# A change to a kernel

A Trainium2 kernel in raw Bass. Each change is traced through the code before it is run; then its result is given, and at the end why.

## The inputs

From the reference program:

~~~python
kernel_name = 'mk_gps_d2_gnn_r16_65ac3d'
~~~

The reference program's inputs, by name, type and shape:

~~~text
x: float32 [1250, 768]
src: int32 [21250]
dst: int32 [21250]
L0_gnn_W1: float32 [768, 768]
L0_gnn_a_src1: float32 [4, 192]
L0_gnn_a_dst1: float32 [4, 192]
L0_gnn_b1: float32 [768]
L0_gnn_W2: float32 [768, 768]
L0_gnn_a_src2: float32 [4, 192]
L0_gnn_a_dst2: float32 [4, 192]
L0_gnn_b2: float32 [768]
L0_mix_qkv_w: float32 [2304, 768]
L0_mix_qkv_b: float32 [2304]
L0_mix_proj_w: float32 [768, 768]
L0_mix_proj_b: float32 [768]
L0_mix_rf: float32 [256, 96]
L0_ffn_router_w: float32 [4, 768]
L0_ffn_router_b: float32 [4]
L0_ffn_w1: float32 [4, 768, 1536]
L0_ffn_b1: float32 [4, 1536]
L0_ffn_w2: float32 [4, 1536, 768]
L0_ffn_b2: float32 [4, 768]
L0_ffn_ln_g: float32 [768]
L0_ffn_ln_b: float32 [768]
L1_gnn_W1: float32 [768, 768]
L1_gnn_att_src1: float32 [768]
L1_gnn_att_dst1: float32 [768]
L1_gnn_b1: float32 [768]
L1_gnn_W2: float32 [768, 768]
L1_gnn_att_src2: float32 [768]
L1_gnn_att_dst2: float32 [768]
L1_gnn_b2: float32 [768]
L1_mix_Wq: float32 [768, 768]
L1_mix_bq: float32 [768]
L1_mix_Wk: float32 [768, 768]
L1_mix_bk: float32 [768]
L1_mix_Wv: float32 [768, 768]
L1_mix_bv: float32 [768]
L1_mix_Wo: float32 [768, 768]
L1_mix_bo: float32 [768]
L1_ffn_router_w: float32 [8, 768]
L1_ffn_w1: float32 [8, 128, 768]
L1_ffn_w2: float32 [8, 768, 128]
~~~

## The kernel

This version passes the check below. Parts that the changes do not touch are left out, as marked.

~~~python
import concourse.bass as bass
from concourse import mybir
from contextlib import ExitStack
F32 = mybir.dt.float32
BF16 = mybir.dt.bfloat16
U16 = mybir.dt.uint16
I32 = mybir.dt.int32
U32 = mybir.dt.uint32
ALU = mybir.AluOpType
ACT = mybir.ActivationFunctionType
AX = mybir.AxisListType.X
N, D = 1250, 768
T, NT = 125, 10
# ... lines 14 to 16 left out
KEYG = 4
# ... lines 18 to 30 left out
H0, C0 = 4, 192
# ... lines 32 to 40 left out
def front(layer):
    if layer > 1:
        seq = [("h", (t, 0)) for t in range(NT)] + [("asrow", 0)]
        for t in range(NT):
            seq.append(("h", (t, 1)))
            seq += {3: [("rows", 0), ("step", 0)], 7: [("step", 1)]}.get(t, [])
        return seq
    if layer == 0:
# ... lines 49 to 66 stand in the diff
    def turned(stage, groups=range(3)):
        A.extend(("tr", stage, g, k) for g in groups for k in range(KD))
    def gat(layer):
        heads = H0 if layer < 2 else 1
        def rows(h):
            A.extend(("p", layer, h, i, q) for i in range(2) for q in range(3))
        for what, i in front(layer):
            if what == "h":
                A.append(("h", layer) + i)
            elif what in ("s", "turned_s"):
                A.append((what, i))
            elif what == "asrow":
                A.extend(("asrow", layer, i, q) for q in range(3))
            elif what == "rows":
                rows(i)
        if heads > 1:
            A.append(("pt", layer))
            V.extend(("acc", layer, h, b) for h in range(heads) for b in range(5))
        elif layer == 2:
            for g in range(5):
                V.extend((("acc", 2, g, 0), ("sum", g), ("acc", 2, g, 1), ("acc", 2, g, 2)))
        else:
            V.extend(("acc", layer, g, i) for g in range(5) for i in range(4))
    V.append(("keyt",))
    turned("ln0", range(5))
    for half in range(2):
        for t in range(NT):
            V.append(("v", t, half))
    def qk(b):
        for i, x in enumerate("kq"):
            for c in range(3):
                V.append((x, b, c))
    qk(0)
    for h in range(MH):
        A.extend(("pk", h, i) for i in range(5))
        A.extend(("pq", h, m, c) for m in range(2) for c in range(3))
        V.append(("kv", h))
        if h in BLOCK_AFTER:
# ... lines 105 to 121 stand in the diff
    for g in range(3):
        for k in range(KD):
            (A, V)[k % 2].append(("tr", "lnf", g, k))
    V.append(("logits",))
    for u in range(11):
        if u < 10:
            A.extend(("f1", u, i) for i in range(6))
        if u > 0:
            V.extend(("f2", u - 1, i) for i in range(4))
    turned("ln1", (0,))
    A.extend(("q1", m, 0) for m in range(KD))
    turned("ln1", (1, 2))
    A.extend(("q1", m, c) for c in (1, 2) for m in range(KD))
    V.extend(("k1", p, i) for p in range(5) for i in "bca")
    V.extend(("v1", t, half) for t in range(2) for half in range(2))
    V.extend(("v1", p, i) for p in range(1, 5) for i in "bca")
    V.extend(("kv1", i) for i in range(2))
    V.extend(("n1", t, i) for t in range(NT) for i in range(2))
    turned("mix1")
    V.extend(("proj1", t, half) for t in range(NT) for half in range(2))
# ... lines 142 to 144 left out
    A.extend(("g1", 0, i) for i in range(4))
    turned("lng", (2,))
    V.extend(("router", c) for c in range(3))
    V.append(("router_turned",))
    A.extend(("g1", 1, i) for i in range(4))
    V.append(("imp",))
    for c in range(6):
        if 1 < c < 5:
            A.extend(("g1", c, i) for i in range(4))
        if c == 0:
            V.append(("gates_turned",))
            V.extend(("gb", 0, i) for i in range(4))
        if c > 0:
            V.extend(("g2", c - 1, i) for i in (range(4) if c == 1 else "bca"))
    return V, A
def gps_kernel(nc, w, out):
    V_LIST, A_LIST = plan()
    V_AT = {name: i for i, name in enumerate(V_LIST)}
    A_AT = {name: i for i, name in enumerate(A_LIST)}
    counts = [nc.dram_tensor(f"count_matrix{i}", [CNT, 1], U16).ap() for i in range(2)]
# ... lines 165 to 170 stand in the diff
    XMID0, X1, X2, XMID1, X3 = range(5)
    ctx = ExitStack()
    with ctx:
        def sem(name):
            return ctx.enter_context(nc.semaphore(name))
        ARENA = 53200
        arena = ctx.enter_context(nc.sbuf_tensor("arena", [128, ARENA], F32))
# ... lines 178 to 180 left out
        def mem(at, *shape):
            n = 1
            for s in shape:
                n *= s
            assert at + n <= ARENA, (at, shape)
            v = arena[:, at:at + n]
            if len(shape) == 1:
                return v
            names = "abcd"[:len(shape)]
            return v.rearrange(f"p ({' '.join(names)}) -> p {' '.join(names)}",
                               **{k: s for k, s in zip(names[1:], shape[1:])})
        XT_AT, B_AT, C_AT, D_AT = 0, 7500, 15260, 22940
        W_AT = D_AT + 6250
        F_AT = W_AT + KD * (D + 8)
        ROW_AT = ARENA - 6 * D
        K_AT = ROW_AT - 952
        XT = mem(XT_AT, KD, N)
# ... lines 198 to 203 left out
        ROW = [mem(ROW_AT + i * D, D) for i in range(6)]
        used = [K_AT]
        def small(*shape):
# ... lines 207 to 211 left out
            assert used[0] <= ROW_AT
            return mem(at, *shape) if shape else None
        IDENT = small(128)
# ... lines 215 to 221 left out
        ASC, ADC = SC2[:, 0], SC2[:, 1]
# ... lines 223 to 238 left out
        CO = small(16)
        IS = small(2, 4)
        B1C = small(2, HM)
        RW0 = small(KD, 4)
        RZ2 = small(2, 3, 2)
        BC = [small(KD) for _ in range(2)]
# ... lines 245 to 250 stand in the diff
        AT = mem(B_AT, KD, N)
        QK_AT = F_AT
        QKW = [mem(QK_AT + i * 1536, 2, KD, 128) for i in range(2)]
        QT, KT, SQ1, SQ2 = (mem(QK_AT + 3072 + i * N, N) for i in range(4))
        SQ3 = ROW[1][:, 0:500]
        PQ = mem(QK_AT + 8072, 2, N)
# ... lines 257 to 275 left out
        KEY_ROWS = [mem(edges_at, KEYG * T), in_d(KEYG * T)]
# ... lines 277 to 282 left out
        CS = [mem(F_AT + 4608, N), mem(F_AT + 4608 + N, N), mem(C_AT + 6250, N)]
        COUNTS = [arena[:, at:at + N].bitcast(U16).rearrange("p (a b) -> p a b", a=2)
                  for at in (F_AT + 7108, ROW_AT + N, ROW_AT + 2 * N)]
        SLOT_M = [mem(F_AT + 8358 + i * D, D) for i in range(2)]
        ZERO = in_d(N)
        QT3, KT3 = ZERO, in_d(N)
# ... lines 289 to 292 left out
        ET4 = [mem(F_AT + i * N, N) for i in range(4)]
        ET1 = [mem(F_AT + i * 2500, NT, 250) for i in range(2)]
        E2_AT = F_AT + 5000
        E24 = [mem(E2_AT + i * N, N) for i in range(2)]
        E21 = mem(E2_AT, NT, 250)
        SUMS = [arena[:, ROW_AT + (2 + i) * D:ROW_AT + (3 + i) * D].bitcast(BF16)[:, 0:N] for i in range(2)]
        PROW_0 = [[mem(F_AT + 7500, N), mem(B_AT + 6360, N)], [mem(B_AT + 3860 + i * N, N) for i in range(2)]]
        SCT = mem(F_AT, N)
        PROW_1 = [[mem(F_AT + 7500 + (2 * s + i) * N, N) for i in range(2)] for s in range(2)]
        PROWS = [PROW_0, PROW_1, PROW_1, PROW_1]
        ASROW_0 = [mem(C_AT + 6250, N), mem(ROW_AT, N)]
        ASROW_1 = [mem(F_AT + 12500, N), mem(F_AT + 3750, N)]
        ASROWS = [ASROW_0, ASROW_1, ASROW_1, ASROW_1]
        TURNED = [mem(C_AT + 6250, 2, 250), mem(C_AT + 6750, 2, 250), mem(F_AT + 11536, 2, 250)]
        WSUM = [ROW[3][:, i * 250:(i + 1) * 250] for i in range(2)]
# ... lines 308 to 328 left out
        QT1 = mem(D_AT, KD, N)
# ... lines 330 to 336 left out
        XS = [mem(D_AT + KD * N + i * 1500, 4, 3, T) for i in range(2)]
        assert D_AT + KD * N + 3000 <= F_AT
# ... lines 339 to 362 left out
        LGT = mem(B_AT, N)
        GATE_ROWS = mem(B_AT + N, T)
        GATE_B = [mem(at, 2, E1, T) for at in (B_AT + 1400, B_AT + 3400, B_AT + 5400, C_AT)]
        v_filled, a_filled = sem("v_filled"), sem("a_filled")
        v_drained, a_drained = sem("v_drained"), sem("a_drained")
# ... lines 368 to 384 left out
        mask_saved = sem("mask_saved")
        max_done = sem("maxima_made")
        b1_loaded, lt8_made = sem("b1_loaded"), sem("lt8_made")
        neg_loaded, ct_loaded = [sem(f"neg_loaded{i}") for i in range(5)], sem("ct_loaded")
        norm_row_made = sem("norm_row_made")
        wa_made, wa_kept = sem("score_weights_made"), sem("score_weights_kept")
        gw_loaded = [sem(f"gat_weight_loaded{i}") for i in range(4)]
# ... lines 392 to 397 stand in the diff
        et_made, et_used = sem("weights_made"), sem("weights_used")
        et_summed, xt_made = sem("weights_summed"), sem("next_input_made")
        y_loaded = [sem(f"tiles_loaded{i}") for i in range(5)]
        y_stored = [sem(f"tiles_stored{i}") for i in range(5)]
        pooled, routed, gate_exp = sem("pooled"), sem("experts_chosen"), sem("gate_exp")
        idx_made = sem("expert_index_made")
        rw_loaded = sem("router_loaded")
# ... lines 405 to 426 left out
        def _(pe):
            count = {"V": 0, "A": 0}
            def fill(ring, name):
                at, banks, drained = (V_AT, BANKS_V, v_drained) if ring == "V" else (A_AT, BANKS_A, a_drained)
                i = at[name]
                assert i == count[ring], (name, i, count[ring])
                count[ring] += 1
                if i >= len(banks):
                    pe.wait_ge(drained, i - len(banks) + 1)
                return banks[i % len(banks)]
            def ring_of(stage, k):
                return "V" if stage == "lnf" and k % 2 else "A"
            def mm(o, lhsT, rhs, start, stop, share=False):
                return pe.matmul(o, lhsT, rhs, start=start, stop=stop, skip_group_check=share)
            def turn(stage, source, ready, groups=range(3), table=TG):
                for g in groups:
                    t0, n = table[g]
                    for k in range(KD):
                        ready(t0 + n - 1)
                        ring = ring_of(stage, k)
                        b = fill(ring, ("tr", stage, g, k))
                        for i in range(n):
                            last = pe.transpose(b[:, i * T:(i + 1) * T], source[0:T, t0 + i, k * 128:(k + 1) * 128],
                                                IDENT[0:T, 0:T])
                        last.then_inc(v_filled if ring == "V" else a_filled, 1)
            def turned(stage, g=2):
                pe.wait_ge(a_drained, A_AT[("tr", stage, g, KD - 1)] + 1)
            def natural_product(ring, name, weight, n, xt, blocks=KD, n0=0, tile=0):
                b = fill(ring, name)
# ... lines 456 to 458 left out
                last.then_inc(v_filled if ring == "V" else a_filled, 1)
# ... lines 460 to 466 left out
            b = fill("V", ("keyt",))
            pe.transpose(b[0:T, 0:128], KEYT[:, 0, :], IDENT)
            pe.transpose(b[0:T, 128:EC], KEYT[0:EC - 128, 1, :], IDENT[0:EC - 128, 0:EC - 128]).then_inc(v_filled, 1)
# ... lines 470 to 476 left out
            def qk(blk):
                pe.wait_ge(qkw_loaded[blk % 2], 48 * (blk // 2 + 1))
                for i, x in ((1, "k"), (0, "q")):
                    for c, (n0, n) in enumerate(CH):
                        b = fill("V", (x, blk, c))
# ... lines 482 to 487 left out
            for h in range(MH):
# ... lines 489 to 491 left out
                for i in range(5):
                    b = fill("A", ("pk", h, i))
# ... lines 494 to 496 left out
                    last.then_inc(a_filled, 1)
                pe.wait_ge(folded, 6 * blk + 6)
                for m in range(2):
                    for c, (n0, n) in enumerate(CH):
                        b = fill("A", ("pq", h, m, c))
                        mm(b[:, 0:n], RFT[:, m * 128:(m + 1) * 128], qt[:, n0:n0 + n],
                           True, True).then_inc(a_filled, 1)
                pe.wait_ge(a_drained, A_AT[("pk", h, 4)] + 1)
                pe.wait_ge(v_ones, 1)
                pe.wait_ge(v_drained, V_AT[("v", NT - 1, 1)] + 1)
                b = fill("V", ("kv", h))
# ... lines 508 to 514 left out
                pe.wait_ge(a_drained, A_AT[("pq", h, 1, 2)] + 1)
                pe.wait_ge(v_drained, V_AT[("kv", h)] + 1)
                for i in range(2):
                    b = fill("V", ("num", h, i))
# ... lines 519 to 527 left out
            def mask(j):
                pe.wait_ge(count_summed, j + 1)
                for g, (t0, n) in enumerate(TG):
                    b = fill("V", ("mask", j, g))
                    for i in range(n):
                        last = pe.transpose(b[0:T, i * T:(i + 1) * T], CS[j % 3][0:T, (t0 + i) * T:(t0 + i + 1) * T],
                                            IDENT[0:T, 0:T])
                    last.then_inc(v_filled, 1)
            def column_rows(name, col):
                for q, (t0, n) in enumerate(TG):
                    b = fill("A", name + (q,))
                    for i in range(n):
                        last = pe.transpose(b[:, i * T:(i + 1) * T], col[0:T, t0 + i:t0 + i + 1].to_broadcast([T, 128]),
                                            IDENT[0:T, 0:T])
                    last.then_inc(a_filled, 1)
            pe.wait_ge(wa_made, 1)
            pe.wait_ge(h_ones, 1)
# ... lines 545 to 560 stand in the diff
                scores = 2 * heads
                beside = scores if layer != 1 else 0
                pe.wait_ge(wa_made, layer + 1)
                pe.wait_ge(h_ones, (2, 3, 4, 4)[layer])
                for what, i in front(layer):
                    if what == "asrow":
                        pe.wait_ge(as_made, layer + 1)
                        column_rows(("asrow", layer, i), ASC[:, i, :])
                    elif what == "h":
# ... lines 570 to 572 left out
                        natural_product("A", ("h", layer) + i, weight, HALF + beside * (1 - half), XT,
                                        n0=half * HALF + (scores if half else scores - beside), tile=t)
                    elif what == "s":
                        n0, n = CH[i]
                        b = fill("A", ("s", i))
                        for k in range(KD):
                            last = mm(b[0:2 * H0, 0:n], WS8[:, k, 0:2 * H0], XT[:, k, n0:n0 + n], k == 0, k == KD - 1)
                        last.then_inc(a_filled, 1)
                    elif what == "turned_s":
                        pe.wait_ge(a_drained, A_AT[("s", 2)] + 1)
                        b = fill("A", ("turned_s", 0))
                        for t in range(NT):
                            last = pe.transpose(b[0:T, t * 2 * H0:(t + 1) * 2 * H0], SCT[0:2 * H0, t * T:(t + 1) * T],
                                                IDENT[0:2 * H0, 0:2 * H0])
                        last.then_inc(a_filled, 1)
                    elif what == "rows":
                        rows(layer, i)
            def turned_columns(layer):
                pe.wait_ge(p_made, (layer + 1) * H0)
                b = fill("A", ("pt", layer))
                n = (H0 - 1) * NT
                for i, col in enumerate((P1C, P2C)):
                    last = pe.transpose(b[0:n, i * T:(i + 1) * T], col[0:T, 1:H0, :].rearrange("p a b -> p (a b)"),
                                        IDENT[0:T, 0:T])
                last.then_inc(a_filled, 1)
            def gat4(layer):
                gat_front(layer)
                turned_columns(layer)
                pe.wait_ge(a_drained, A_AT[("h", layer, NT - 1, 1)] + 1)
                for h in range(H0):
                    banks = [None] * 5
                    for j in range(NT):
                        n = (layer * H0 + h) * NT + j
                        pe.wait_ge(et_made, n + 1)
                        for t in range(NT):
                            if j == 0 and t % 2 == 0:
                                banks[t // 2] = fill("V", ("acc", layer, h, t // 2))
# ... lines 610 to 616 left out
            def rows(layer, h, parts=range(2)):
                pe.wait_ge(p_made, (0, H0, 2 * H0, 2 * H0 + 1)[layer] + h + 1)
                for i in parts:
                    column_rows(("p", layer, h, i), (P1C, P2C)[i][:, h, :])
            def gat1_turned():
                gat_front(2)
                pe.wait_ge(a_drained, A_AT[("h", 2, NT - 1, 1)] + 1)
                for g in range(5):
                    pe.wait_ge(et_made, 80 + g + 1)
                    for i in range(3):
                        b = fill("V", ("acc", 2, g, i))
# ... lines 628 to 633 left out
                        if i == 0:
                            pe.wait_ge(et_summed, g + 1)
                            b = fill("V", ("sum", g))
                            mm(b[:, 0:250], ONES[0:T, 0:1].to_broadcast([T, 128]), WSUM[g % 2][0:T],
                               True, True).then_inc(v_filled, 1)
            def gat1(layer):
                gat_front(layer)
                pe.wait_ge(a_drained, A_AT[("h", layer, NT - 1, 1)] + 1)
                for g in range(5):
                    pe.wait_ge(et_made, 80 + (layer - 2) * 5 + g + 1)
                    for tt in range(2):
                        for p in range(2):
                            b = fill("V", ("acc", layer, g, 2 * tt + p))
# ... lines 647 to 658 left out
            b = fill("V", ("logits",))
            mm(b[:, 0:4], ONES[:, 0:1].to_broadcast([128, 128]), POOLC[:, 0:4], True, True).then_inc(v_filled, 1)
            for u in range(11):
                if u < 10:
                    e, c = divmod(u, 5)
                    for i in range(6):
                        if c == 0:
                            pe.wait_ge(f1_first[i] if e == 0 else f1_loaded[e], 16)
                        b = fill("A", ("f1", u, i))
# ... lines 668 to 674 left out
                        last.then_inc(a_filled, 1)
# ... lines 676 to 686 left out
            def q1(c):
                n0, n = CH[c]
                for m in range(KD):
# ... lines 690 to 692 left out
                    last.then_inc(a_filled, 1)
# ... lines 694 to 763 left out
            def up1(c, parts=range(4)):
                pe.wait_ge(gw1_loaded, 16)
                for i in parts:
# ... lines 767 to 772 left out
                    last.then_inc(a_filled, 1)
# ... lines 774 to 814 left out
            for t in range(NT):
                last = pe.transpose(b[0:T, t * E1:(t + 1) * E1], LGT[0:E1, t * T:(t + 1) * T], IDENT[0:E1, 0:E1])
# ... lines 817 to 819 left out
            b = fill("V", ("imp",))
            for t in range(NT):
                last = mm(b[:, 0:E1], ONES[0:T, 0:1].to_broadcast([T, 128]), PR[0:T, t, :], t == 0, t == NT - 1)
            last.then_inc(v_filled, 1)
            up1(1, (3,))
            for c in range(6):
                if 1 < c < 5:
                    up1(c)
                if c == 0:
                    pe.wait_ge(gates_made, 1)
                    b = fill("V", ("gates_turned",))
                    pe.transpose(b[0:NT * E1, 0:T], GG[0:T].rearrange("p a b -> p (a b)"),
                                 IDENT[0:T, 0:T]).then_inc(v_filled, 1)
                    for i in range(4):
                        b = fill("V", ("gb", 0, i))
                        for j in range(2):
                            e = 2 * i + j
                            for tt in range(2):
                                last = pe.transpose(b[:, j * 250 + tt * T:j * 250 + (tt + 1) * T],
                                                    GG[0:T, tt, e:e + 1].to_broadcast([T, 128]), IDENT[0:T, 0:T])
                        last.then_inc(v_filled, 1)
                if c > 0:
# ... lines 842 to 849 left out
                    for i in range(4):
                        tt, half = divmod(i, 2)
                        b = fill("V", ("g2", c - 1, i))
# ... lines 853 to 856 left out
            assert count == {"V": len(V_LIST), "A": len(A_LIST)}
        @block.scalar
        def _(act):
            count = [0]
            own = [0]
            def bank(name):
                i = A_AT[name]
                assert i == count[0], (name, i, count[0])
                count[0] += 1
                return BANKS_A[i % ABANKS]
            def turn(stage, into, bias=None, groups=range(3), table=TG):
                for g in groups:
                    t0, n = table[g]
                    for k in range(KD):
                        act.wait_ge(a_filled, A_AT[("tr", stage, g, k)] + 1)
                        b = bank(("tr", stage, g, k))
                        o, i = into[:, k, t0 * T:(t0 + n) * T], b[:, 0:n * T]
                        if bias is None:
                            act.activation(o, i, ACT.Copy).then_inc(a_drained, 1)
                        else:
                            act.activation(o, i, ACT.Relu, bias=bias[:, k:k + 1]).then_inc(a_drained, 1)
# ... lines 878 to 914 left out
            for h in range(MH):
                for i in range(5):
                    act.wait_ge(a_filled, A_AT[("pk", h, i)] + 1)
                    b = bank(("pk", h, i))
                    act.activation(PK[0:T, 2 * i:2 * i + 2, :].rearrange("p a b -> p (a b)"), b[0:T, 0:2 * RF],
                                   ACT.Exp).then_inc(a_drained, 1)
                for m in range(2):
                    for c, (n0, n) in enumerate(CH):
                        act.wait_ge(a_filled, A_AT[("pq", h, m, c)] + 1)
                        b = bank(("pq", h, m, c))
                        act.activation(PQ[:, m, n0:n0 + n], b[:, 0:n], ACT.Exp).then_inc(a_drained, 1)
# ... lines 926 to 928 left out
            def rows(layer, h, parts=range(2)):
                for i in parts:
                    for q, (t0, n) in enumerate(TG):
                        act.wait_ge(a_filled, A_AT[("p", layer, h, i, q)] + 1)
                        b = bank(("p", layer, h, i, q))
                        act.activation(PROWS[layer][h % 2][i][:, t0 * T:(t0 + n) * T], b[:, 0:n * T],
                                       ACT.Copy).then_inc(a_drained, 1)
# ... lines 936 to 941 stand in the diff
                    act.wait_ge(prow_loaded[h % 2], 32 * (2 * layer + (h + 1) // 2) if h % 2 else 32 * (layer + 1))
                m = n - 4
                if m >= 0:
                    ml, mh, mj = m // (H0 * NT), m // NT % H0, m % NT
                    if mj < NT - 1:
                        act.wait_ge(et_used, (ml * H0 + mh) * (NT - 1) + mj + 1)
                    else:
                        act.wait_ge(v_filled, V_AT[("acc", ml, mh, 4)] + 1)
                act.activation(ET4[n % 4][0:T, :], PROWS[layer][h % 2][0][0:T, :], ACT.Exp, bias=ASC[0:T, h, j:j + 1])
# ... lines 951 to 959 left out
            def step1(layer, i):
                n = 80 + (layer - 2) * 5 + i
                act.wait_ge(a_drained, A_AT[("p", layer, 0, 1, 2)] + 1)
# ... lines 963 to 965 left out
                for j in range(NT):
                    act.activation(ET1[i % 2][0:T, j, :], PROW_1[0][0][0:T, cols], ACT.Exp, bias=ASC[0:T, 0, j:j + 1])
# ... lines 968 to 973 left out
            def h_tile(layer, t, half):
                act.wait_ge(a_filled, A_AT[("h", layer, t, half)] + 1)
                b = bank(("h", layer, t, half))
                if layer < 2:
                    o = hn_pair(layer, t, half)
                    v = b[0:T, 0:HALF]
                    if layer == 0 and half == 0:
                        act.activation(SC2[0:T, :, :, t], b[0:T, 0:2 * H0].rearrange("p (a h) -> p a h", a=2), ACT.Copy)
                        v = b[0:T, 2 * H0:HALF + 2 * H0]
                    v = v.rearrange("p (a b) -> p a b", a=2)
                else:
                    o = HN1[0:T, t, half * HALF:(half + 1) * HALF]
                    v = b[0:T, 0:HALF]
                    if half == 0:
                        act.activation(SC2[0:T, :, 0, t], b[0:T, 0:2], ACT.Copy)
# ... lines 989 to 996 stand in the diff
                    act.activation(ASROWS[layer][h % 2][:, t0 * T:(t0 + n) * T], b[:, 0:n * T],
                                   ACT.Copy).then_inc(a_drained, 1)
# ... lines 999 to 1006 stand in the diff
                if layer in (0, 2):
                    for k in range(2):
                        act.wait_ge(slot_stored[k], (160, 0, 480)[layer])
                done = 0
                for what, i in front(layer):
                    if what == "h":
                        h_tile(layer, *i)
                    elif what == "s":
                        n0, n = CH[i]
                        act.wait_ge(a_filled, A_AT[("s", i)] + 1)
                        act.activation(SCT[0:2 * H0, n0:n0 + n], bank(("s", i))[0:2 * H0, 0:n], ACT.Copy).then_inc(a_drained, 1)
                    elif what == "turned_s":
                        act.wait_ge(a_filled, A_AT[("turned_s", 0)] + 1)
                        act.activation(SC2[0:T], bank(("turned_s", 0))[0:T, 0:2 * H0 * NT].rearrange(
                            "p (t a h) -> p a h t", t=NT, a=2), ACT.Copy).then_inc(a_drained, 1)
                    elif what == "asrow":
                        asrow(layer, i)
                    elif what == "rows":
                        rows(layer, i)
# ... lines 1026 to 1028 left out
                if layer < 2:
                    act.wait_ge(a_filled, A_AT[("pt", layer)] + 1)
                    b = bank(("pt", layer))
                    act.activation(PT[0:(H0 - 1) * NT].rearrange("p a b -> p (a b)"), b[0:(H0 - 1) * NT, 0:2 * T],
                                   ACT.Copy).then_inc(a_drained, 1)
# ... lines 1034 to 1045 left out
            def turn_lnf(g):
                t0, n = TG[g]
                for k in range(0, KD, 2):
                    act.wait_ge(a_filled, A_AT[("tr", "lnf", g, k)] + 1)
                    b = bank(("tr", "lnf", g, k))
                    act.activation(XT[:, k, t0 * T:(t0 + n) * T], b[:, 0:n * T], ACT.Copy,
                                   accum_out=POOL3[:, k, g:g + 1]).then_inc(a_drained, 1)
# ... lines 1053 to 1065 left out
            for u in range(10):
# ... lines 1067 to 1072 left out
                for i in range(6):
                    act.wait_ge(a_filled, A_AT[("f1", u, i)] + 1)
# ... lines 1075 to 1079 left out
                    last.then_inc(a_drained, 1)
# ... lines 1081 to 1096 left out
            act.activation(NBQ1, BQ1, ACT.Copy, scale=-1.0).then_inc(act_step, 1)
# ... lines 1098 to 1100 left out
            for c, (n0, n) in enumerate(CH):
                if c == 1:
                    turn("ln1", XT, groups=(1, 2))
                for m in range(KD):
                    if (c, m) == (0, 2):
                        pair_deviation(9)
                    act.wait_ge(a_filled, A_AT[("q1", m, c)] + 1)
# ... lines 1108 to 1113 left out
                    act.activation(TR[n_te % 2][:, 0:n], b[:, 0:n], ACT.Relu, bias=BQ1[:, m:m + 1]).then_inc(a_drained, 1)
# ... lines 1115 to 1141 left out
            def up1(c):
                for i in range(4):
                    act.wait_ge(a_filled, A_AT[("g1", c, i)] + 1)
                    b = bank(("g1", c, i))
                    act.activation(GA[c % 2][:, 2 * i:2 * i + 2, :], b[:, 0:500].rearrange("p (a b) -> p a b", a=2),
                                           ACT.Silu).then_inc(a_drained, 1)
# ... lines 1148 to 1155 left out
        def _(dve):
            count = [0]
            own = [0]
            def bank(name):
                i = V_AT[name]
                assert i == count[0], (name, i, count[0])
                count[0] += 1
                return BANKS_V[i % VBANKS]
# ... lines 1164 to 1238 left out
            def key_group():
                i = keys.pop(0)
                dve.wait_ge(rows_loaded[i % 2], 16 * (i // 2 + 1))
                for j in range(min(KEYG, EC - i * KEYG)):
                    c = i * KEYG + j
                    row = KEY_ROWS[i % 2][0:T, j * T:(j + 1) * T]
# ... lines 1245 to 1300 left out
            def score_weights(layer, blocks):
                heads = H0 if layer < 2 else 1
                a_s, a_d = (ROW[4], ROW[0], ROW[2], ROW[3], ROW[0], ROW[4], ROW[1], ROW[2])[2 * layer:2 * layer + 2]
# ... lines 1304 to 1309 left out
                for k in blocks:
                    for h in range(heads):
                        for i, row in enumerate((a_s, a_d)):
                            cols = slice(h * width, (h + 1) * width)
                            after(tok[i])
                            ins = dve.tensor_tensor_reduce(WA_PART[layer][i], weight[:, k, cols], row[:, cols], 1.0, 0.0,
# ... lines 1316 to 1322 left out
            now(dve.tensor_tensor(ROW[5][0:T], ROW[1][0:T], ROW[5][0:T], ALU.add))
# ... lines 1324 to 1326 left out
            for h in range(MH):
# ... lines 1328 to 1332 left out
                for i in range(2):
# ... lines 1334 to 1339 left out
                    dve.tensor_tensor(Y[0:T, 5 * i:5 * i + 5, h * MD:(h + 1) * MD], v[:, :, 0:MD],
                                              r.unsqueeze(2).to_broadcast([T, 5, MD]), ALU.mult).then_inc(v_drained, 1)
# ... lines 1342 to 1345 left out
                elif 3 < h < 7:
# ... lines 1347 to 1365 left out
            def count_sum(j):
# ... lines 1367 to 1370 left out
                dve.tensor_tensor(own_block, own_block, IDENT[0:T, 0:T], ALU.add).then_inc(count_summed, 1)
            def mask(t, half):
# ... lines 1373 to 1377 left out
                for g, (t0, n) in enumerate(TG):
                    dve.wait_ge(v_filled, V_AT[("mask", j, g)] + 1)
                    b = bank(("mask", j, g))
                    dve.tensor_scalar(NEG[0:T, t0:t0 + n, j * T:(j + 1) * T],
                                              b[0:T, 0:n * T].rearrange("p (a b) -> p a b", a=n),
                                              0.0, NEG_BIG, ALU.is_equal, ALU.mult).then_inc(v_drained, 1)
                if j + 1 < NT:
                    count_sum(j + 1)
            heads_done, maxima_done = [0], [0]
# ... lines 1387 to 1393 stand in the diff
                after(tok[n % 2])
                ins = dve.tensor_tensor_reduce(SUMS[n % 2][0:T] if layer < 2 else E24[n % 2][0:T, :], NEG[0:T, t, :],
                                               ASROWS[layer][h % 2][0:T, :], 1.0, -3e38, ALU.add, ALU.max, MX[0:T, h, t:t + 1])
                if t < NT - 1:
                    tok[n % 2] = step(ins)
                    return
                ins.then_inc(max_done, 1)
                heads_done[0] += 1
                dve.wait_ge(max_done, heads_done[0])
# ... lines 1403 to 1408 left out
            def source_scores(layer):
                hs = slice(0, H0 if layer < 2 else 1)
                dve.wait_ge(a_drained, A_AT[("turned_s", 0) if layer == 1 else ("h", layer, NT - 1, 0)] + 1)
                dve.tensor_scalar(AS2[0:T, hs], ASC[0:T, hs], SLOPE, None, ALU.mult).then_inc(as_made, 1)
# ... lines 1413 to 1420 left out
            for t in range(NT):
                project("proj", t, SLOT_M, ROW[5], mask)
                for _ in range(MAXIMA_AFTER.get(t, 0)):
                    maximum(0, *maxima.pop(0))
            assert not maxima
            def gat4(layer):
# ... lines 1427 to 1429 left out
                def drain_head(h):
                    for k in range(5):
# ... lines 1432 to 1437 left out
                        if layer == 0:
                            dve.tensor_tensor(Y[0:T, 2 * k:2 * k + 2, cols], v[:, :, 0:C0],
                                              r.unsqueeze(2).to_broadcast([T, 2, C0]), ALU.mult).then_inc(v_drained, 1)
# ... lines 1441 to 1484 left out
            def gat1(layer):
# ... lines 1486 to 1510 left out
                def drain_turned(g):
# ... lines 1512 to 1518 left out
                    for i in range(3):
                        dve.wait_ge(v_filled, V_AT[("acc", 2, g, i)] + 1)
                        b = b0 if i == 0 else bank(("acc", 2, g, i))
                        dve.tensor_tensor(TURNED[i], b[:, 0:500].rearrange("p (a b) -> p a b", a=2),
                                          WRCP.unsqueeze(1).to_broadcast([128, 2, 250]), ALU.mult).then_inc(v_drained, 1)
# ... lines 1524 to 1557 left out
            dve.wait_ge(a_drained, A_AT[("tr", "lnf", 2, KD - 2)] + 1)
# ... lines 1559 to 1563 left out
            dve.scalar_tensor_tensor(LG[:, :], b[:, 0:4], 1.0 / N, RB[:, :], ALU.mult, ALU.add).then_inc(v_drained, 1)
# ... lines 1565 to 1597 left out
            def clamp(u, i):
                dve.wait_ge(a_drained, A_AT[("f1", u, i)] + 1)
# ... lines 1600 to 1762 left out
            for c, (n0, n) in enumerate(CH):
# ... lines 1764 to 1768 left out
                if c == 1:
                    dve.wait_ge(m1w[1], 16)
                    dve.wait_ge(a_drained, A_AT[("tr", "ln1", 2, KD - 1)] + 1)
# ... lines 1772 to 1903 left out
            for c in range(6):
                if c == 0:
# ... lines 1906 to 1910 left out
                    for i in range(4):
                        dve.wait_ge(a_drained, A_AT[("g1", 0, i)] + 1)
# ... lines 1913 to 1916 left out
                elif c < 5:
                    dve.wait_ge(gate_rows_loaded[c - 1], 16)
                    for i in range(4):
                        dve.wait_ge(a_drained, A_AT[("g1", c, i)] + 1)
# ... lines 1921 to 2001 left out
        def _(sp):
            def load(o, i, s):
                sp.dma_start(o, i).then_inc(s, 16)
# ... lines 2005 to 2009 left out
            def vf(name):
                sp.wait_ge(v_filled, V_AT[name] + 1)
            def af(name):
                sp.wait_ge(a_filled, A_AT[name] + 1)
# ... lines 2014 to 2020 left out
            def zeros_store(k):
                load(counts[k].rearrange("(p c n) o -> p c (n o)", p=128, c=NT // 2),
                     ZERO.bitcast(U16).unsqueeze(1).to_broadcast([128, NT // 2, 2 * N]), zeros_written)
            def key_rows_load(first, last):
                for i in range(first, last):
                    if i >= 2:
                        sp.wait_ge(rows_used, i - 1)
                    n = min(KEYG, EC - i * KEYG)
                    row = key_dram[i * KEYG:i * KEYG + n, :].rearrange("c p -> (c p)").rearrange("(o n) -> o n", o=1)
                    load(KEY_ROWS[i % 2][0:T, 0:n * T], row.to_broadcast([T, n * T]), rows_loaded[i % 2])
# ... lines 2031 to 2034 left out
            sp.wait_ge(keyt_made, 1)
            load(key_dram[0:128], KEYT[:, 0, :], keyt_saved)
            load(key_dram[128:EC], KEYT[0:EC - 128, 1, :], keyt_saved)
            sp.wait_ge(zeros_made, 1)
            x_load(2)
            zeros_store(0)
            sp.wait_ge(keyt_saved, 32)
# ... lines 2042 to 2051 left out
            def block_load(blk):
                g, r = divmod(blk, 3)
                for i in range(2):
                    load(QKW[blk % 2][:, i, :, 0:MD], w["mix0_qk"][4 * g + r][:, i], qkw_loaded[blk % 2])
                    if blk > 1:
                        sp.wait_ge(qkw_loaded[blk % 2], 48 * (blk // 2) + 16 * (i + 1))
                load(QKW[blk % 2][:, :, :, MD:128], w["mix0_qk"][4 * g + 3][:, :, :, 32 * r:32 * r + 32], qkw_loaded[blk % 2])
            def pieces_load(o, i, s, behind=lambda k: None):
                for k in range(KD):
                    for half in range(2):
                        n = slice(half * HALF, (half + 1) * HALF)
                        load(o[:, k, n], i[:, k, n], s)
                        sp.wait_ge(s, 16 * (2 * k + half + 1))
# ... lines 2065 to 2068 left out
            load(RB, w["ffn0_rb"].to_broadcast([128, 4]), rw_loaded)
# ... lines 2070 to 2077 left out
            sp.wait_ge(v_drained, V_AT[("v", NT - 1, 1)] + 1)
# ... lines 2079 to 2085 left out
            sp.wait_ge(wa_kept, 1)
# ... lines 2087 to 2097 left out
            def residual(n_pass, src, slots, dst, beside=lambda t: None, reused=lambda t: None,
                         behind=lambda t: None, begun=False):
                def get(t):
                    residual_get(n_pass, src, slots, t)
                if not begun:
                    get(0)
                    get(1)
                beside(0)
                beside(1)
                for t in range(NT):
                    n = n_pass * NT + t
                    sp.wait_ge(slot_done, n + 1)
                    o = dst[t * T:(t + 1) * T, :]
                    tile_load(o, slots[n % 2], slot_stored[n % 2])
                    stores[n % 2] += 32
                    behind(t)
                    if t + 2 < NT:
                        sp.wait_ge(slot_stored[n % 2], stores[n % 2])
                        reused(t)
                        get(t + 2)
                        beside(t + 2)
                for k in range(2):
                    sp.wait_ge(slot_stored[k], stores[k])
# ... lines 2121 to 2128 left out
            for t in range(2):
                residual_get(0, x, SLOT_M, t)
            for k in range(2):
                sp.wait_ge(added[k], 16 * (EC // 2))
            def count_load(j):
                if j >= 3:
                    sp.wait_ge(count_summed, j - 2)
                for k in range(2):
                    tile_load(COUNTS[j % 3][:, k, :], counts[k][j * T * N:(j + 1) * T * N, :].rearrange("(p n) o -> p (n o)", p=T),
# ... lines 2138 to 2147 stand in the diff
            sp.wait_ge(mask_saved, 64)
            af(("h", 0, NT - 1, 1))
            load(WS8[:, :, 2 * H0:], w["gat1_w"], gw_loaded[1])
            def target_rows(layer, between=lambda: None):
                sp.wait_ge(a_drained, A_AT[("pt", layer)] + 1)
                for i in range(2):
                    load(prow_dram[layer][i], PT[0:(H0 - 1) * NT, i, :], prow_saved)
                sp.wait_ge(prow_saved, 32 * (layer + 1))
                for h in range(1, H0):
                    if h == 2:
                        between()
                    if h > 1:
                        sp.wait_ge(slopes_made, (layer * H0 + h - 1) * NT)
                    for i in range(2):
                        row = prow_dram[layer][i, (h - 1) * NT:h * NT, :].rearrange("t q -> (t q)").rearrange("(o n) -> o n", o=1)
                        load(PROWS[layer][h % 2][i][0:T], row.to_broadcast([T, N]), prow_loaded[h % 2])
            def mask_load(stage, pieces=range(5)):
                for i in pieces:
                    if i % 2 == 0:
                        af(("tr", stage, i // 2, KD - 1))
                    tile_load(NEG[:, 2 * i:2 * i + 2, :].rearrange("p a b -> p (a b)"), neg_dram[:, 2 * i * N:(2 * i + 2) * N],
                              neg_loaded[i])
            target_rows(0)
            mask_load("gat0")
# ... lines 2172 to 2177 stand in the diff
                sp.wait_ge(v_drained, V_AT[("acc", 1, H0 - 1, i)] + 1)
                tiles_store(res[X1], i)
            sp.wait_ge(idx_made, 1)
            chosen = [sp.value_load(IDXI[0:1, 0:1], min_val=0, max_val=3)]
            for i, n0, n in ((0, 0, 128), (6, 128, 128), (1, 256, 256), (2, 512, 256), (3, 768, 256), (4, 1024, 256), (5, 1280, 256)):
                m = slice(n0, n0 + n)
                load(W1[:, :, m], w["ffn0_w1"][bass.DynSlice(chosen[0], 1)].rearrange(
                    "e p (k n) -> (e p) k n", k=KD)[:, :, m], f1_first[i])
                if i == 6:
                    chosen.append(sp.value_load(IDXI[0:1, 1:2], min_val=0, max_val=3))
                    for s in range(2):
                        load(B1C[:, s, :], w["ffn0_b1"][bass.DynSlice(chosen[s], 1)].rearrange("e p n -> (e p) n"), b1_loaded)
            for s in range(2):
                load(ROW[2 + s], w["ffn0_b2"][bass.DynSlice(chosen[s], 1), :].to_broadcast([128, D]), frow_loaded)
            for i in range(5):
                sp.wait_ge(y_stored[i], 32)
# ... lines 2194 to 2201 left out
            def mixer_load(t):
                if t == 7:
                    sp.wait_ge(act_made, 10)
# ... lines 2205 to 2210 left out
            residual(1, res[X1], SLOT_F, res[X2], mixer_load, lambda t: sp.wait_ge(pair_normed, t + 1))
            row_load(5, "gat3_b", grow_loaded[3])
            for t in range(2):
                residual_get(2, res[X2], SLOT_1, t)
# ... lines 2215 to 2222 left out
            residual(2, res[X2], SLOT_1, res[XMID1],
                     lambda t: mask_load("mix1", {0: (0, 1), 7: (2, 3), 9: (4,)}.get(t, ())), begun=True)
# ... lines 2225 to 2228 left out
            sp.wait_ge(max_done, 2 * H0 + 2)
            tiles_load(res[XMID1])
            for i in range(5):
                if i == 3:
                    sp.wait_ge(et_made, 90)
                    load(GW1, w["ffn1_w1"], gw1_loaded)
                    load(RWT, w["ffn1_rw"], grw_loaded)
                sp.wait_ge(v_drained, V_AT[("acc", 3, i, 3)] + 1)
                tiles_store(res[X3], i)
            load(GW2, w["ffn1_w2"], gw2_loaded)
            for i in range(5):
                sp.wait_ge(y_stored[i], 64)
            def gate_rows(t):
                if t == 1:
                    sp.wait_ge(gate_rows_made, 1)
                    load(gates_dram, GATE_ROWS[0:NT * E1], gate_rows_saved)
                    sp.wait_ge(gate_rows_saved, 16)
                    for c in range(1, 5):
                        rows = gates_dram[2 * c * E1:2 * (c + 1) * E1, :].rearrange("a b -> (a b)").rearrange(
                            "(o n) -> o n", o=1)
                        load(GATE_B[c - 1].rearrange("p a b c -> p (a b c)"), rows.to_broadcast([128, 2 * E1 * T]),
                             gate_rows_loaded[c - 1])
            residual(3, res[X3], SLOT_2, out, gate_rows)
def _inputs(inputs):
# ... lines 2253 to 2257 left out
    def row(v):
# ... lines 2259 to 2261 left out
    out = {
# ... lines 2263 to 2267 left out
        "mix0_bv": row(qkv_b[2 * D:]), "mix0_bp": row(g["L0_mix_proj_b"]),
        "mix0_wp": by_rows(g["L0_mix_proj_w"].T), "mix0_rf": g["L0_mix_rf"].T,
        "ffn0_rw": by_rows(g["L0_ffn_router_w"].T), "ffn0_rb": row(g["L0_ffn_router_b"]),
# ... lines 2271 to 2273 left out
        "ffn0_b2": g["L0_ffn_b2"], "ffn0_g": row(g["L0_ffn_ln_g"]), "ffn0_b": row(g["L0_ffn_ln_b"]),
        "mix1_wq": by_rows(g["L1_mix_Wq"]), "mix1_wk": by_rows(g["L1_mix_Wk"]), "mix1_wv": by_rows(g["L1_mix_Wv"]),
        "mix1_wo": by_rows(g["L1_mix_Wo"]), "mix1_bq": g["L1_mix_bq"].reshape(KD, 128).T,
        "mix1_bk": row(g["L1_mix_bk"]), "mix1_bv": row(g["L1_mix_bv"]), "mix1_bo": row(g["L1_mix_bo"]),
# ... lines 2278 to 2281 left out
    for i, (layer, n) in enumerate(((0, 1), (0, 2), (1, 1), (1, 2))):
        a = "a" if layer == 0 else "att"
        out[f"gat{i}_w"] = by_rows(g[f"L{layer}_gnn_W{n}"])
        out[f"gat{i}_as"] = row(g[f"L{layer}_gnn_{a}_src{n}"])
        out[f"gat{i}_ad"] = row(g[f"L{layer}_gnn_{a}_dst{n}"])
        out[f"gat{i}_b"] = row(g[f"L{layer}_gnn_b{n}"])
# ... lines 2288 to 2302 left out
~~~

## The check

Each version is built for the chip and then run in the instruction-level simulator with its race detector on. The run must end, and the outputs must be finite and agree with the reference within bounds. A version can fail by a data race, a semaphore race, a deadlock, NaN or inf, wrong values, a read of memory that it has not written, or a refusal by the build. The simulator fills memory that was never written with NaN and refuses most reads of bytes that still belong to an earlier tile.

## Change 1, to the kernel above

~~~diff
--- before.py
+++ after.py
@@ -49,18 +49,17 @@
         seq = []
         for t in range(NT):
             seq.append(("h", (t, 1)))
-            seq += {3: [("asrow", 3)], 4: [("rows", 0)], 5: [("step", 0)], 8: [("step", 1)]}.get(t, [])
+            seq += {4: [("rows", 0)], 5: [("step", 0)], 8: [("step", 1)]}.get(t, [])
         return seq
     seq = [("s", c) for c in range(3)]
     for t in range(NT):
         seq.append(("h", (t, 0)))
-        seq += {0: [("turned_s", 0)], 1: [("asrow", 0), ("asrow", 1)], 8: [("asrow", 2)]}.get(t, [])
+        seq += {0: [("turned_s", 0)]}.get(t, [])
     for t in range(NT):
         seq.append(("h", (t, 1)))
-        seq += {2: [("asrow", 3)], 4: [("rows", 0)], 5: [("step", 0)], 8: [("step", 1)]}.get(t, [])
+        seq += {4: [("rows", 0)], 5: [("step", 0)], 8: [("step", 1)]}.get(t, [])
     return seq
 COUNTS_BESIDE = {0: (3,), 1: (4,), 2: (5, 6), 3: (7, 8), 4: (9,)}
-ASROW_AFTER = {4: (0, 1), 8: (2,)}
 MAXIMA_AFTER = {5: 5, 6: 4, 7: 4, 8: 4, 9: 23}
 def plan():
     V, A = [], []
@@ -105,17 +104,14 @@
             qk(BLOCK_AFTER[h])
         V.extend(("num", h, i) for i in range(2))
     turned("mix0")
-    def asrow(h):
-        A.extend(("asrow", 0, h, q) for q in range(3))
     for t in range(NT):
         A.append(("h", 0, t, 0))
+    A.append(("ast",))
     for t in range(NT):
         for half in range(2):
             if 2 * t + half < NT:
                 V.extend(("mask", 2 * t + half, g) for g in range(3))
             V.append(("proj", t, half))
-        for h in ASROW_AFTER.get(t, ()):
-            asrow(h)
     gat(0)
     turned("gat0")
     gat(1)
@@ -165,6 +161,7 @@
     ct_dram = nc.dram_tensor("ct_saved", [T, NT * N], U16).ap()
     neg_dram = nc.dram_tensor("neg_saved", [T, NT * N], BF16).ap()
     key_dram = nc.dram_tensor("key_rows", [EC, T], F32).ap()
+    as_dram = nc.dram_tensor("source_rows", [2, H0 * NT, T], F32).ap()
     prow_dram = [nc.dram_tensor(f"target_rows{i}", [2, (H0 - 1) * NT, T], F32).ap() for i in range(2)]
     gates_dram = nc.dram_tensor("gate_rows", [NT * E1, T], F32).ap()
     res = [nc.dram_tensor(f"residual{i}", [N, D], F32).ap() for i in range(5)]
@@ -245,6 +242,7 @@
         POOL3 = small(KD, 3)
         POOLW = small(KD, 3, 4)
         WA1S = small(KD, 2 * H0)
+        AST = ROW[2][:, 2 * T:3 * T]
         PT = ROW[2][:, 0:2 * T].rearrange("p (a b) -> p a b", a=2)
         STATS4 = ROW[5][:, 0:NT * H0 * 6].rearrange("p (a b c) -> p a b c", a=NT, b=H0)
         V0 = mem(B_AT, NT, MH, MD + 1)
@@ -392,6 +390,7 @@
         grow_loaded = [sem(f"gat_rows_loaded{i}") for i in range(4)]
         as_made, p_made, h_ones = sem("source_scores_made"), sem("target_scores_made"), sem("h_ones_made")
         gatb_loaded, bc_loaded = sem("gat1_bias_loaded"), sem("gat0_bias_loaded")
+        as_saved, asrow_loaded = sem("source_rows_saved"), [sem(f"source_rows_loaded{i}") for i in range(2)]
         prow_saved, prow_turned = sem("target_rows_saved"), sem("target_rows_turned")
         prow_loaded = [sem(f"target_rows_loaded{i}") for i in range(2)]
         slopes_made, larger_made = sem("slopes_made"), sem("larger_made")
@@ -545,16 +544,14 @@
             for t in range(NT):
                 natural_product("A", ("h", 0, t, 0), WS8, HALF + 2 * H0, XT, tile=t)
             pe.wait_ge(a_drained, A_AT[("h", 0, NT - 1, 0)] + 1)
+            b = fill("A", ("ast",))
+            pe.transpose(b[0:H0 * NT, 0:T], ASC[0:T].rearrange("p a b -> p (a b)"), IDENT[0:T, 0:T]).then_inc(a_filled, 1)
             pe.wait_ge(wp_loaded, 192)
             for t in range(NT):
                 for half in range(2):
                     if 2 * t + half < NT:
                         mask(2 * t + half)
                     natural_product("V", ("proj", t, half), WP, HALF, AT, n0=half * HALF, tile=t)
-                if t == 4:
-                    pe.wait_ge(v_drained, V_AT[("mask", NT - 1, 2)] + 1)
-                for h in ASROW_AFTER.get(t, ()):
-                    column_rows(("asrow", 0, h), ASC[:, h, :])
             def gat_front(layer):
                 heads = H0 if layer < 2 else 1
                 weight = (WS8, WS8, WS, WS)[layer]
@@ -936,6 +933,8 @@
             def step4(layer, i):
                 h, j = divmod(i, NT)
                 n = layer * H0 * NT + i
+                if (layer, i) == (1, 0):
+                    act.wait_ge(as_saved, 32)
                 if h == 0:
                     act.wait_ge(a_drained, A_AT[("p", layer, 0, 1, 2)] + 1)
                 elif j == 0:
@@ -989,8 +988,6 @@
                         v = b[0:T, 2:HALF + 2]
                 act.activation(o, v, ACT.Copy).then_inc(a_drained, 1)
             def asrow(layer, h):
-                if h > 1:
-                    act.wait_ge(max_done, layer * H0 + h - 1)
                 for q, (t0, n) in enumerate(TG):
                     act.wait_ge(a_filled, A_AT[("asrow", layer, h, q)] + 1)
                     b = bank(("asrow", layer, h, q))
@@ -999,8 +996,8 @@
             act.wait_ge(h_ones, 1)
             for t in range(NT):
                 h_tile(0, t, 0)
-            for h in range(H0 - 1):
-                asrow(0, h)
+            act.wait_ge(a_filled, A_AT[("ast",)] + 1)
+            act.activation(AST[0:H0 * NT], bank(("ast",))[0:H0 * NT, 0:T], ACT.Copy).then_inc(a_drained, 1)
             def gat(layer):
                 step = step4 if layer < 2 else step1
                 act.wait_ge(h_ones, (2, 3, 4, 4)[layer])
@@ -1387,7 +1384,9 @@
             def maximum(layer, h, t):
                 n = maxima_done[0]
                 maxima_done[0] += 1
-                if t == 0:
+                if t == 0 and layer < 2:
+                    dve.wait_ge(asrow_loaded[h % 2], 16 * (2 * layer + h // 2 + 1))
+                elif t == 0:
                     dve.wait_ge(a_drained, A_AT[("asrow", layer, h, 2)] + 1)
                 if 0 < layer < 3 and h == 0 and t % 2 == 0:
                     dve.wait_ge(neg_loaded[t // 2], 32 * layer)
@@ -2138,10 +2137,26 @@
                               count_loaded[j % 3])
             for j in range(3):
                 count_load(j)
-            def later_counts(t):
+            def source_row(layer, h):
+                if h > 1:
+                    sp.wait_ge(max_done, layer * H0 + h - 1)
+                row = as_dram[layer, h * NT:(h + 1) * NT, :].rearrange("t q -> (t q)").rearrange("(o n) -> o n", o=1)
+                load(ASROWS[layer][h % 2][0:T], row.to_broadcast([T, N]), asrow_loaded[h % 2])
+            def beside_projection(t):
                 for j in COUNTS_BESIDE.get(t, ()):
                     count_load(j)
-            residual(0, x, SLOT_M, res[XMID0], later_counts, begun=True)
+                if t == 0:
+                    sp.wait_ge(a_drained, A_AT[("ast",)] + 1)
+                    load(as_dram[0], AST[0:H0 * NT], as_saved)
+                if t == 6:
+                    sp.wait_ge(as_saved, 16)
+                    sp.wait_ge(v_drained, V_AT[("mask", NT - 1, 2)] + 1)
+                    source_row(0, 0)
+                    source_row(0, 1)
+                if t == 9:
+                    source_row(0, 2)
+            residual(0, x, SLOT_M, res[XMID0], beside_projection, begun=True)
+            source_row(0, 3)
             sp.wait_ge(v_drained, V_AT[("mask", NT - 1, 2)] + 1)
             tile_load(ct_dram, CT.rearrange("p a b -> p (a b)"), mask_saved)
             tile_load(neg_dram, NEG.rearrange("p a b -> p (a b)"), mask_saved)
@@ -2172,6 +2187,11 @@
             row_load(4, "ffn0_g", frow_loaded)
             sp.wait_ge(wa_made, 2)
             row_load(0, "ffn0_b", frow_loaded)
+            sp.wait_ge(a_drained, A_AT[("s", 2)] + 1)
+            load(as_dram[1].rearrange("(a t) q -> a (t q)", a=H0), SCT[0:H0], as_saved)
+            sp.wait_ge(as_saved, 32)
+            for h in range(H0):
+                source_row(1, h)
             sp.wait_ge(max_done, 2 * H0)
             target_rows(1, lambda: tiles_load(res[XMID0]))
             for i in range(5):
~~~

### Trace

1. The hunks, in order.
 - `front` and `ASROW_AFTER`: the ("asrow", …) entries of layers 0 and 1 go; layers 2 and 3 keep theirs.
 - `plan`: one `("ast",)` entry joins A after the ten `("h", 0, t, 0)`; the asrow entries after projections 4 and 8 go.
 - `as_dram`: new DRAM tensor [2, 40, 125] F32.
 - `AST = ROW[2][:, 2 * T:3 * T]`: a new view of the arena.
 - `as_saved` and `asrow_loaded[0..1]`: three semaphores.
 - PE: one transpose of ASC into the "ast" bank; `column_rows` and its wait on mask 9 go.
 - `step4`: layer 1, step 0 waits for `as_saved` 32.
 - ACT: `asrow` loses its `max_done` wait; the "ast" bank is copied to AST.
 - `maximum`: layers 0 and 1 wait on `asrow_loaded[h % 2]`.
 - SP: `source_row`, `beside_projection`, and the layer 1 save from SCT followed by four row loads.

2. Ring A order. PE fills ("h",0,0..9,0), then "ast". ACT runs `h_tile(0, t, 0)` ten times, then `bank(("ast",))`. The plan has the same order. For `front(0)` and `front(1)`, PE and ACT both walk the same list, and its remaining names match the plan. The final count assertion is consistent with this.

3. Legality of the transpose. `ASC[0:T].rearrange("p a b -> p (a b)")` has 125 partitions and 4 × 10 = 40 columns; the output is 40 partitions by 125 columns, within one 2 KiB bank. ASC is `SC2[:, 0]`, written by `h_tile(0, t, 0)`. PE waits `a_drained` for ("h",0,9,0), so the reads come after those writes. AST[0:40] is [40, 125], matching `as_dram[0]`. This closes.

4. Do the row loads and their waits agree? For layer 0, heads 0 and 1 wait 16 on their own semaphore; heads 2 and 3 wait 16·(0+1+1) = 32. For layer 1, heads 0 and 1 wait 48, heads 2 and 3 wait 64. Each semaphore receives four loads of 16. `source_row` with h > 1 waits `max_done >= 4·layer + h − 1`, so head 2 reuses slot 0 only after head 0 is done. At most one load per semaphore is outstanding when a wait is made. This agrees.

5. Could the new SP waits deadlock? `beside(6)` is reached in `residual` at t = 4, after `slot_done` 5. It waits for ("mask", 9, 2), which belongs to t = 4, half 1 of the projection loop. DVE does not need `asrow_loaded` until the five maxima after t = 5. `beside(9)` is reached at t = 7 after `get(9)`, so projection 9 already has its tile, and DVE can advance to the maxima that raise `max_done`. `source_row(0, 3)` comes after the residual and the remaining maxima can reach it. No cycle shows.

6. Layer 1 source rows. SP waits `a_drained` for ("s", 2), so SCT is complete; rows 0..3 hold the four source heads. SCT starts at F_AT, the same words as ET4[0], and step4 of (1, 0) waits for `as_saved` 32. The saves before it add 16, then 16, and SP waits for 32 itself before reading `as_dram[1]`. This closes by that wait.

7. Where does AST lie? ROW[2] begins at ROW_AT + 2·768 = ROW_AT + 1536. Columns 250 to 374 of it are words ROW_AT + 1786 to ROW_AT + 1910, in partitions 0..39. Who else owns these words during the projection?
 `COUNTS` uses `(F_AT + 7108, ROW_AT + N, ROW_AT + 2 * N)`, each `arena[:, at:at + N]`. COUNTS[1] is ROW_AT + 1250 to ROW_AT + 2499. AST lies wholly inside it. Halves k = 0 and 1 split at 625 words, ROW_AT + 1875, so AST touches both halves.

8. Are the two uses apart in time? COUNTS[1] holds blocks j = 1, 4 and 7. `for j in range(3): count_load(j)` puts block 1 there before `residual(0, …)`. Block 1 is summed by `count_sum(1)`, called in `mask` of j = 0, after DVE drains ("mask", 0, 2). On PE, `mask(0)` stands after the "ast" transpose. ACT's copy to AST waits only for `a_filled` of "ast". DVE's path to `count_sum(1)` waits `v_filled` of the mask banks and the count load. PE's `mask` waits `count_summed`, and the latest ACT instruction that its printed waits cover before that is ("h",0,9,0), not "ast". Hence nothing orders the ACT write of AST against `count_sum(1)`, nor against the count load of block 1 into the same words. The body of `count_sum` is left out; the buffer it consumes is named by `count_load`, and the load alone already conflicts.

9. Is the later use ordered? `beside(0)` runs `count_load(3)`, then waits for "ast" drained and issues `load(as_dram[0], AST[0:H0 * NT], as_saved)`. `beside(1)` then runs `count_load(4)` into COUNTS[1], after `count_summed >= 2`. It has no wait on `as_saved`; the first one is in the t == 6 branch. The Trainium skill's DMA page states that two DMAs through one engine are not ordered and that only the completion semaphore orders them. So the save of AST and the load of block 4 are in flight together over the same bytes: a read and a write that nothing orders.

10. Would any schedule avoid it? If ACT writes before block 1 lands, the saved source rows hold count bits. If it writes after, counts of block 1 may be destroyed before they are summed. Either way the accesses are unordered, and the simulator's race detector looks at ordering.

11. PT, the neighbouring view at words 1536 to 1785, is written in `gat(0)` after all masks, so it does not meet this.

12. Forecast. The ring order, counts, row slots and SCT reuse hold. AST is laid inside COUNTS[1] while count blocks 1 and 4 pass through, with no wait joining block 1 to the ACT write or either block to the save. The unordered access comes early, before any output is compared, so a data race should be the first report; wrong values would be the consequence.

Verdict before the run: it fails with a data race (chance of passing: 3 in 100).

### Result

The version failed with a data race.

~~~text
RaceCondition: Single-core race (core 0)
WRITE(arena) without proper synchronization with prior op WRITE(arena) that updates counts_loaded1 to 16, but this WRITE only waited on counts_loaded1 >= 0. The prior op is SDMA packets on HWDGE queue of SP (qSPDynamicHW) engines 0,1,2,3,4,5,6,7,8,9,10,11,12,13,14,15 (#140 on engine 0).
Prior Instruction I-14851 :  SP DMACopy out=[dt.uint16@arena_set+99684:[[106400, 112], [1, 1250]]] in=[dt.uint16@count_matrix0_set+156250:[[1250, 112], [1, 1250]]] queue=qSPDynamicHW mode=Copy oob_is_err=True cce_op=AluOpType.bypass single_packet=False ant_dge_precooked=True  update:S[counts_loaded1]+=16
Current Instruction I-7368 : ACT Activation wait:S[a_filled]>=147 out=[dt.float32@arena_set+50378:[[53200, 40], [1, 125]]] in=[dt.float32@psum_set+3584:[[4096, 40], [1, 125]], 0, 1, 0] func=ActivationFunctionType.Copy  update:S[a_drained]++1
~~~

## Trying a fix

Steps 7 and 8 found this: arena word 50378 is AST, uint16 offset 99684 is `COUNTS[1]`, loaded under `counts_loaded1`, and the Activation waits only for `a_filled` 147. AST needs words outside COUNTS and SUMS; the tail of `V0`, past `AT` and `PROW_0`, supplies them.

~~~diff
--- before.py
+++ after.py
@@ -243,5 +243,5 @@
         POOLW = small(KD, 3, 4)
         WA1S = small(KD, 2 * H0)
-        AST = ROW[2][:, 2 * T:3 * T]
+        AST = mem(B_AT + 7610, T)
         PT = ROW[2][:, 0:2 * T].rearrange("p (a b) -> p a b", a=2)
         STATS4 = ROW[5][:, 0:NT * H0 * 6].rearrange("p (a b c) -> p a b c", a=NT, b=H0)
~~~

AST becomes words 15110 to 15234, below C_AT at 15260. `AT` ends at 15000 and `PROW_0` at 15110, so neither printed neighbour meets it, and PE's work on `V0` precedes the `ast` transpose. COUNTS and SUMS are left alone. The risk is an unseen scratch view in this tail, or another fault behind the first, in the row loads; both look less likely than a pass. Chance of passing: 77 in 100.

The patched version passed the check.

The run confirms that words 15110 to 15234 serve the source scores without a reported race and that the row loads agree in values; the patched version was not run on a chip. It cures the fault and gives up no overlap. The try's "outside COUNTS and SUMS" asks too much: `as_saved` 16 precedes the row loads that every layer 0 maximum awaits. That no unprinted view holds the tail stays a guess. Waits on `count_summed` and `as_saved` could mend it in place.

## Why change 1 failed

The deciding rule, from the Trainium skill's DMA page, is that a DMA's data is known to have landed only at its full semaphore count. ACT never waited for that count before writing the same words.

Before the change the source scores had no copy in those words: ACT wrote them from PSUM straight into `ASROWS`, and PE's wait for mask 9 stood first.

A chip can be harmed too: counts may overwrite scores, or scores may overwrite counts before they are summed. Whether a given run goes wrong depends on timing (not run).

The trace in hindsight. The forecast was right. Steps 7 and 8 decided it, with "the load alone already conflicts".

Step 10 is false in part: "If ACT writes before block 1 lands, the saved source rows hold count bits". The save waits for the "ast" drain, not for `counts_loaded1`, so it could also read before block 1 lands.

Step 9's second race, the save of AST against the load of block 4, is not in the message (not run); the patched version removes it by the same move. Step 8 touched left-out `count_sum` lines, and step 5 the unprinted order of `maxima`; the patched version's pass supports step 5's finding of no deadlock.

To carry over. When a change adds a view into a hand-laid arena, work out its word range and compare it with every other view of those words that is live then, including DMA buffers defined under another name. For each overlap, find the wait that orders the two.
